# A change to a kernel

A Trainium2 kernel in raw Bass. Each change is traced through the code before it is run; then its result is given, and at the end why.

## The inputs

From the reference program:

~~~python
kernel_name = 'mk_decoder_preln_d1_seqx_r2_241b6b'
~~~

The reference program's inputs, by name, type and shape:

~~~text
x: float32 [8, 224, 512]
ctx_1024: float32 [8, 750, 512]
L0_attn_mask: int32 [2, 1024]
L0_attn_q_w: float32 [512, 512]
L0_attn_q_b: float32 [512]
L0_attn_k_w: float32 [512, 512]
L0_attn_k_b: float32 [512]
L0_attn_v_w: float32 [512, 512]
L0_attn_v_b: float32 [512]
L0_attn_out_w: float32 [512, 512]
L0_attn_out_b: float32 [512]
L0_xattn_Wq: float32 [512, 512]
L0_xattn_bq: float32 [512]
L0_xattn_Wkv: float32 [512, 1024]
L0_xattn_bkv: float32 [1024]
L0_xattn_Wo: float32 [512, 512]
L0_xattn_bo: float32 [512]
L0_ffn_Wr: float32 [8, 512]
L0_ffn_br: float32 [8]
L0_ffn_Wl1: float32 [8, 512, 2048]
L0_ffn_bl1: float32 [8, 2048]
L0_ffn_Wl2: float32 [8, 1024, 512]
L0_ffn_bl2: float32 [8, 512]
L0_ffn_biases_N: float32 [8]
~~~

## The kernel

This version passes the check below. Parts that the changes do not touch are left out, as marked.

~~~python
from contextlib import ExitStack
import numpy as np
import concourse.bass as bass
from concourse import mybir
F32 = mybir.dt.float32
F32R = mybir.dt.float32r
I32 = mybir.dt.int32
U32 = mybir.dt.uint32
ALU = mybir.AluOpType
ACT = mybir.ActivationFunctionType
AX = mybir.AxisListType
P = 128
BANK = 512
B, S, D = 8, 224, 512
CTX = 750
KT = D // P
HEADS, DH = 16, 32
GROUPS = HEADS // 4
QR = S // 2
CR = CTX // 6
TOK = B * S
# ... lines 22 to 24 left out
STEPS = B * GROUPS
DMA = 16
# ... lines 27 to 30 left out
    whole = rows // DMA * DMA
# ... lines 32 to 40 left out
class Core:
    def __init__(self, nc, sems, clears=False):
        self.nc = nc
        self.stack = ExitStack()
        self.lasting = sems
        self.sems = sems.semaphores
# ... lines 47 to 56 left out
    def sb(self, name, shape, dt=F32):
        return self.stack.enter_context(self.nc.sbuf_tensor(name, shape, dt))
    def bank(self, name):
        return self.stack.enter_context(self.nc.psum_tensor(name, [P, BANK], F32))
    def sem(self, name):
        self.sems.append(self.nc.alloc_semaphore(name=name))
        return self.sems[-1]
EXPERTS, HID = 8, 1024
TILES = TOK // QR
STEP_ROWS = P
MOST_STEPS = -(-TOK // STEP_ROWS)
FIRST_TILES = 12
FIRST_STEPS = 3
FIRST_ROWS = FIRST_STEPS * STEP_ROWS
SPOTS = EXPERTS * MOST_STEPS + 1
# ... lines 72 to 75 left out
HCH = 4
HC = HID // HCH
def opening_phase(nc, sems, *, x, ctx, weights, biases, q, k, v, middle, w_raw, xh, k_lin_out, k_hot_out, q_rows_out, first_qk, first_ctx, first_max, ident):
    TT = 4
    N = TT * QR
    CHUNKS = TOK // N
    TB, OB = 3, 5
    RING, VR = 3, 2
    ROWS = 4 * HEADS
    rows_p = "(t p) d -> p t d"
    m_hi, m_lo, c_in, m_b_col = middle
    names = ["wq", "wk", "wv"]
    raw_at = {"wq": 0, "wk": 1, "wv": 0, "wo": 1, "m_wk": 0, "m_wv": 1, "m_wq": 0}
    turn_at, prod_at = {}, {}
    def note(table, *key):
        table[key] = len(table)
# ... lines 92 to 98 left out
    for kk in range(KT):
        note(turn_at, "h", 0, kk)
    note(turn_at, "wq", 1)
    for ch in range(CHUNKS):
# ... lines 103 to 112 left out
    with Core(nc, sems) as c:
        grid_and_q = c.sb("z_grid", [ROWS + 4, CTX])
        lin_and_hot = c.sb("z_k_lin", [ROWS + 4, CTX])
        grid, q_rows = grid_and_q[0:ROWS, :], grid_and_q[ROWS:ROWS + 4, 0:S]
        k_lin, k_hot = lin_and_hot[0:ROWS, :], lin_and_hot[ROWS:ROWS + 4, :]
# ... lines 118 to 122 left out
        w_hi = {n: c.sb(f"p_{n}_hi", [P, KT, D], F32R) for n in names}
# ... lines 124 to 141 left out
        o_bank = [c.bank(f"p_o_bank{i}") for i in range(OB)]
        w_loaded = {n: c.sem(f"p_{n}_loaded") for n in raw_at}
# ... lines 144 to 157 left out
        t_ready = c.sem("p_t_ready")
# ... lines 159 to 162 left out
        o_free = c.sem("p_o_free")
# ... lines 164 to 171 left out
        turn = c.sem("p_turn")
# ... lines 173 to 175 left out
        with nc.Block() as block:
            @block.sync
            def _(sp):
# ... lines 179 to 189 left out
                        sp.dma_start((q if n == "wq" else k)[m, part, :, N * ch:N * ch + N], as_f32(tile[:, i, :])).then_inc(t_stored[i], DMA)
                def store_v(ch, t):
                    sp.wait_ge(o_free, prod_at["wv", ch, t] + 1)
                    sp.sem_inc(turn, 1)
                    r0 = N * ch + QR * t
                    sp.dma_start(v[r0:r0 + QR, :], v_sb[:, t % VR, :]).then_inc(v_stored[t % VR], DMA)
                def load_first():
                    for n in ("m_wv", "m_wq"):
                        sp.wait_ge(w_ready[n], KT)
                    sp.sem_inc(turn, 1)
                    for r, (q_part, k_part) in enumerate(zip(QUERY_PARTS, KEY_PARTS)):
                        rows = slice(DH * r, DH * r + DH)
                        for tile, dram, part in ((first_qk[0], q, q_part), (first_qk[1], k, k_part)):
                            sp.dma_start(as_f32(tile[rows, :, :]), dram[0, part, :, 0:S].rearrange("(h p) t -> p h t", p=DH)).then_inc(first_loaded, DMA)
                for i in range(2):
                    t0 = TT // 2 * i
                    sp.dma_start(xh[:, 0, t0:t0 + TT // 2, :], x[QR * t0:QR * t0 + N // 2, :].rearrange(rows_p, p=QR)).then_inc(x_first_loaded[i], DMA)
                sp.dma_start(w_raw[:, raw_at["wq"], 0, :], weights["wq"][0:P, :]).then_inc(w_first_loaded, DMA)
                sp.dma_start(w_raw[:, raw_at["wq"], 1:KT, :], weights["wq"][P:D, :].rearrange("(k p) n -> p k n", p=P)).then_inc(w_loaded["wq"], DMA)
                load_w("wk")
                for j, n in enumerate(("wq", "wk", "m_wk", "m_wq")):
                    sp.dma_start(b_raw[:, j, :], biases[n].rearrange("(m p) -> p m", p=P),
                                 allow_slow_non_contiguous=True).then_inc(bias_loaded, DMA)
                sp.dma_start(v_bias[:, :], biases["wv"].partition_broadcast(P)).then_inc(bias_loaded, DMA)
                load_w_behind("wv", "wq")
                for ch in range(CHUNKS):
                    for m in range(KT):
                        store_t("wq", ch, m)
                    if ch == 0:
                        load_w_behind("wo", "wk")
                    if ch == 1:
# ... lines 221 to 236 stand in the diff
                for i in range(VR):
                    sp.wait_ge(v_stored[i], CHUNKS * TT // VR * DMA)
            @block.gpsimd
            def _(pool):
                done = [0]
                def then(instruction):
                    done[0] += 1
                    instruction.then_inc(grid_step, 1)
                    pool.wait_ge(grid_step, done[0])
                def load_x(ch):
                    if ch >= 2:
                        pool.wait_ge(t_ready, turn_at["h", ch - 2, KT - 1] + 1)
                        pool.sem_inc(turn, 1)
                    pool.dma_start(xh[:, ch % 2, :, :], x[N * ch:N * ch + N, :].rearrange(rows_p, p=QR)).then_inc(x_loaded[ch % 2], DMA)
                pool.wait_ge(w_loaded["wk"], DMA)
                pool.sem_inc(turn, 1)
# ... lines 253 to 286 left out
            def _(pe):
# ... lines 288 to 351 left out
                def first_scores(hh):
# ... lines 353 to 355 left out
                    rows = slice(0, 3 * DH)
# ... lines 357 to 360 left out
                for ch in range(CHUNKS):
                    for n in ("wq", "wk"):
# ... lines 363 to 366 left out
                    for t in range(TT):
                        project("wv", ch, t)
                        if ch + 1 < CHUNKS:
                            turn_h(ch + 1, t)
                        else:
# ... lines 372 to 377 stand in the diff
                    n = turn_at[key]
                    act.wait_ge(t_ready, n + 1)
                    act.activation(hi, t_bank[n % TB][:, 0:width], ACT.Copy, scale=scale).then_inc(thi_ready, 1)
                def weight_hi(n, part):
                    at = turn_at[n, part]
                    out = w_hi[n][:, :, P * part:P * part + P] if n in BY_ROWS else w_hi[n][:, part:part + 1, :]
                    act.wait_ge(t_ready, at + 1)
                    act.activation(out, t_bank[at % TB][:, :].rearrange("p (k n) -> p k n", k=KT if n in BY_ROWS else 1),
                                   ACT.Copy, scale=QSCALE if n == "wq" else 1.0).then_inc(thi_ready, 1)
                def hidden_hi(ch, kk):
                    turned(("h", ch, kk), hT_hi[:, ch % 2, kk, :], N)
                def middle_hi(n, kk):
                    act.wait_ge(w_loaded[n], DMA)
                    act.activation(w_hi[n][:, kk, :], w_raw[:, raw_at[n], kk, :], ACT.Copy, scale=QSCALE if n == "m_wq" else 1.0).then_inc(whi_ready[n], 1)
# ... lines 392 to 428 left out
            def _(dve):
# ... lines 430 to 540 left out
def constants(nc, sems, ident):
    cleared = sems.enter_context(nc.semaphore("const_cleared"))
    with nc.Block() as block:
        @block.gpsimd
        def _(pool):
            pool.memset(ident[:, :], 0.0).then_inc(cleared, 1)
            pool.wait_ge(cleared, 1)
            pool.affine_select(out=ident[:, :], in_=ident[:, :], compare_op=ALU.not_equal, fill=1.0,
                               base=0, pattern=[[-1, P]], channel_multiplier=1)
def step_parts(first):
    rows = 3 * DH + 4
    return (first[0:rows, 0:4 * S].rearrange("p (h t) -> p h t", h=4),
            first[0:rows, 4 * S:8 * S].rearrange("p (h t) -> p h t", h=4))
def chunk_parts(second):
    n = KT * 4 * CR
    return (second[:, 0:n].rearrange("p (k n) -> p k n", k=KT), second[:, n:2 * n].rearrange("p (k n) -> p k n", k=KT))
def first_parts(first):
# ... lines 558 to 564 stand in the diff
    CU = KT + CT
    UNITS = CHUNKS * CU
    LATE = 5
# ... lines 568 to 570 left out
    SLOTS = 3
# ... lines 572 to 574 left out
    KB = KA + 4
    LIN = CTX - 2 * CR
    rows2 = "(t p) d -> p t d"
    v_parts = len(row_parts(CR))
    w_hi, w_lo, c_in, b_col = middle
# ... lines 580 to 590 left out
    turn_at, prod_at = {}, {}
    def note(table, *key):
        table[key] = len(table)
    for s in range(STEPS):
        for hh in range(4):
# ... lines 596 to 618 left out
    for kk in range(KT):
# ... lines 620 to 625 left out
    with Core(nc, sems, clears=True) as c:
# ... lines 627 to 636 left out
        k_st = c.sb("m_k_st", [KB, SLOTS, 4, S], F32R)
# ... lines 638 to 659 left out
        or_bank = c.bank("m_or_bank")
        t_bank = [c.bank(f"m_t_bank{i}") for i in range(2)]
        o_bank = [c.bank(f"m_o_bank{i}") for i in range(2)]
        cross_bank = [s_bank, *st_bank]
        cross_parts = [first_parts(first), first_parts(second)]
        cross_ready = c.sem("m_cross_ready")
        cross_done = c.sem("m_cross_done")
# ... lines 667 to 675 left out
        t_ready = c.sem("m_t_ready")
# ... lines 677 to 680 left out
        o_free = c.sem("m_o_free")
# ... lines 682 to 697 left out
        k_stored = [c.sem(f"m_k_stored{i}") for i in range(RING)]
        cv_stored = [c.sem(f"m_cv_stored{i}") for i in range(VR)]
# ... lines 700 to 705 stand in the diff
            def _(sp):
                def load_qk(s):
                    b, g, i = s // GROUPS, s % GROUPS, (s - 1) % SLOTS
                    if s > SLOTS:
                        sp.wait_ge(st_ready, 4 * (s - SLOTS + 1))
                        sp.sem_inc(turn, 1)
                    for r, (q_part, k_part) in enumerate(zip(QUERY_PARTS, KEY_PARTS)):
                        rows = slice(DH * r, DH * r + DH)
                        for tile, dram, part in ((q_at[s], q1, q_part), (k_at[s], k1, k_part)):
                            sp.dma_start(as_f32(tile[rows, :, :]), dram[g, part, :, S * b:S * b + S]
                                         .rearrange("(h p) t -> p h t", p=DH)).then_inc(qk_loaded[i], DMA)
                def load_v(s):
                    b, g, i = s // GROUPS, s % GROUPS, s % SLOTS
                    if s >= SLOTS:
                        sp.wait_ge(pv_done, s - SLOTS + 1)
                        sp.sem_inc(turn, 1)
                    sp.dma_start(v_sb[:, i, :, :], v1[S * b:S * b + S, P * g:P * g + P]
                                 .rearrange(rows2, p=QR)).then_inc(v_loaded[i], DMA)
                def store_unit(n):
                    ch, m = unit_of(n)
                    sp.wait_ge(o_free, prod_at["ctx", ch, m] + 1)
# ... lines 727 to 736 left out
                def store_x1(b):
                    sp.wait_ge(o_free, prod_at["out", b, 1] + 1)
                    sp.sem_inc(turn, 1)
                    sp.dma_start(x1[S * b:S * b + S, :].rearrange(rows2, p=QR), x_new[:, :, :]).then_inc(x1_stored, DMA)
                def store_q(b):
                    for m in range(KT):
                        sp.wait_ge(o_free, prod_at["q", b, m] + 1)
                        sp.sem_inc(turn, 1)
                        for part, tile in enumerate((qt_hi, qt_lo)):
                            sp.dma_start(q2[m, part, :, S * b:S * b + S], as_f32(tile[:, m, :])).then_inc(q_stored[m], DMA)
                def load_cross(g, tile):
                    tile_q, tile_k = first_parts(tile)
                    for r, (q_part, k_part) in enumerate(zip(QUERY_PARTS, KEY_PARTS)):
                        rows = slice(DH * r, DH * r + DH)
                        for part_of, dram, part, n in ((tile_q, q2, q_part, S), (tile_k, k2, k_part, CTX)):
                            sp.dma_start(as_f32(part_of[rows, :, :]), dram[g, part, :, 0:n].rearrange("(h p) t -> p h t", p=DH)).then_inc(first_loaded[g], DMA)
                    sp.dma_start(as_f32(tile_k[KA:KA + 4, :, :]), k_lin[g].rearrange("h r c -> r h c")).then_inc(first_loaded[g], DMA)
                    sp.dma_start(as_f32(tile_k[KA + 4:KA + 8, :, :]), k_hot).then_inc(first_loaded[g], DMA)
                    sp.dma_start(as_f32(tile_q[KA:KA + 4, :, :]), q_rows).then_inc(first_loaded[g], DMA)
                load_qk(1)
                load_v(0)
# ... lines 758 to 766 stand in the diff
                    for n in range(unit_begin[s] + 1, unit_begin[s + 1]):
                        store_unit(n)
                    if s == STEPS - 4:
# ... lines 770 to 773 left out
                        sp.sem_inc(turn, 1)
                        load_cross(0, first)
                    if s == STEPS - 2:
                        sp.wait_ge(o_ready, prod_at["ctx", CHUNKS - 2, CU - 1] + 1)
                        sp.sem_inc(turn, 1)
                        load_cross(1, second)
# ... lines 780 to 785 left out
                store_x1(B - 1)
                for n in late_units[2:5]:
# ... lines 788 to 793 stand in the diff
                    sp.wait_ge(cv_stored[i], CHUNKS * CT // VR * v_parts * DMA)
                for m in range(KT):
# ... lines 796 to 798 left out
            def _(pool):
                def load_ctx(ch):
                    if ch > 1:
                        pool.wait_ge(t_ready, turn_at["ctx", ch - 1, KT - 1] + 1)
                        pool.sem_inc(turn, 1)
                    whole = ctx[CN * ch:CN * ch + CN, :].rearrange(rows2, p=CR)
                    for a, z in row_parts(CR):
                        pool.dma_start(c_in[a:z, :, :], whole[a:z, :, :]).then_inc(ctx_loaded, DMA)
                def load_x(b):
                    if b:
                        pool.wait_ge(t_ready, turn_at["h", b - 1, KT - 1] + 1)
                        pool.sem_inc(turn, 1)
# ... lines 811 to 823 left out
                def sums(s, hh):
                    pool.wait_ge(exp_done, 4 * s + hh + 1)
                    if s:
                        pool.wait_ge(pv_done, s)
                    pool.tensor_tensor(prob_sum[:, hh, :], prob[:, hh, 0, :], prob[:, hh, 1, :], ALU.add).then_inc(sum_done, 1)
# ... lines 829 to 860 left out
            def _(pe):
# ... lines 862 to 1030 left out
                turn_h(B - 1, (2, 3))
                cross_scores(11)
                cross_scores(12)
# ... lines 1034 to 1039 stand in the diff
                    n = turn_at[key]
                    act.wait_ge(t_ready, n + 1)
                    act.activation(hi, t_bank[n % 2][:, 0:width], ACT.Copy).then_inc(thi_ready, 1)
                def minus_max(s):
                    n = turn_at["max", s]
                    act.wait_ge(t_ready, n + 1)
                    act.activation(q_at[s][KA:KB, :, :], t_bank[n % 2][0:4, 0:S].unsqueeze(1).broadcast_to([4, 4, S]),
                                   ACT.Copy, scale=-1.0).then_inc(nm_ready, 1)
# ... lines 1048 to 1051 left out
                def keys_hi(n):
                    ch, m = unit_of(n)
                    if m < KT:
# ... lines 1055 to 1058 left out
                        act.activation(kt_hi[:, kk % RING, :], o_bank[u % 2][:, 0:CN], ACT.Identity, bias=b_col[:, 0, m:m + 1]).then_inc(ohi_ready, 1)
                    elif ch + 1 < CHUNKS:
                        turned(("ctx", ch + 1, m - KT), cT_hi[(ch + 1) % 2][:, m - KT, :], CN)
                def queries_hi(b):
                    for m in range(KT):
# ... lines 1064 to 1067 left out
                        act.activation(qt_hi[:, m, :], o_bank[u % 2][:, 0:S], ACT.Identity, bias=b_col[:, 1, m:m + 1]).then_inc(ohi_ready, 1)
# ... lines 1069 to 1079 left out
                act.wait_ge(const_ready, 3)
                last_rows(0)
                for s in range(STEPS):
# ... lines 1083 to 1091 stand in the diff
                        if hh == 3:
                            if s >= 4 and s % 4 == 2:
                                queries_hi(s // 4 - 1)
# ... lines 1095 to 1101 left out
            def _(dve):
# ... lines 1103 to 1210 left out
                cross_maximum(11)
                cross_maximum(12)
# ... lines 1213 to 1219 stand in the diff
    KQ = 3 * DH
    KD = KQ + 4
    KB = KD + 4
    SLOTS = GROUPS
# ... lines 1224 to 1226 left out
    z, pick, mask, before = routing
    rows, x_row, table, table_sb = places["rows"], places["x_row"], places["table"], places["table_sb"]
    w1_raw, w2_raw, w1_hi, w1_lo = (experts[n] for n in ("w1_raw", "w2_raw", "w1_hi", "w1_lo"))
    w2_hi, xT_hi, xT_lo = experts["w2_hi"], experts["xT_hi"], experts["xT_lo"]
    GOES = {20: (0, 8), 28: (8, FIRST_TILES)}
    RANKED = {20: 3, 28: 2}
    MOST = 8
    STORING = 25
# ... lines 1235 to 1238 left out
        table[key] = len(table)
    for hh in range(4):
# ... lines 1241 to 1243 left out
        for hh in range(4):
# ... lines 1245 to 1267 left out
    with Core(nc, sems) as c:
        LOADED = 2
        (q0, k0), (q1, k1), (q2, k2) = first_parts(first), first_parts(second), first_parts(third)
        q_st = [q0, q1, q2, c.sb("a_q_st3", [KB, 4, S], F32R)]
        k_st = [k0, k1, k2, c.sb("a_k_st3", [KB, 4, CTX], F32R)]
# ... lines 1273 to 1282 left out
        row_max = c.sb("a_row_max", [QR, 2, 8])
# ... lines 1284 to 1286 left out
        w_raw = rows
# ... lines 1288 to 1329 left out
        w_hi = c.sb("a_w_hi", [P, KT, D], F32R)
# ... lines 1331 to 1333 left out
        or_bank = [c.bank(f"a_or_bank{i}") for i in range(2)]
# ... lines 1335 to 1338 left out
        const_ready = c.sem("a_const_ready")
        d_ready = c.sem("a_d_ready")
# ... lines 1341 to 1347 stand in the diff
        x_loaded = c.sem("a_x_loaded")
        xb_ready = c.sem("a_xb_ready")
# ... lines 1350 to 1371 left out
        turn = c.sem("a_turn")
# ... lines 1373 to 1379 left out
        w2hi_ready, t_ready, xhi_ready, t_free = signals["w2hi_ready"], signals["t_ready"], signals["xhi_ready"], signals["t_free"]
# ... lines 1381 to 1384 left out
        with nc.Block() as block:
            @block.sync
            def _(sp):
                def load_qk(s):
                    b, g, i = s // GROUPS, s % GROUPS, s % SLOTS
                    if s >= SLOTS:
                        sp.wait_ge(st_ready, st_at["s", s - SLOTS, 3, RP - 1] + 1)
                        sp.sem_inc(turn, 1)
                    for r, (q_part, k_part) in enumerate(zip(QUERY_PARTS, KEY_PARTS)):
                        rows = slice(DH * r, DH * r + DH)
                        sp.dma_start(as_f32(q_st[i][rows, :, :]), q[g, q_part, :, S * b:S * b + S]
                                     .rearrange("(h p) t -> p h t", p=DH)).then_inc(qk_loaded[i], DMA)
                        sp.dma_start(as_f32(k_st[i][rows, :, :]), k[g, k_part, :, CTX * b:CTX * b + CTX]
                                     .rearrange("(h p) t -> p h t", p=DH)).then_inc(qk_loaded[i], DMA)
                def load_v(s):
                    b, g, i = s // GROUPS, s % GROUPS, s % SLOTS
                    if s >= SLOTS:
                        sp.wait_ge(pv_done, s - SLOTS + 1)
                        sp.sem_inc(turn, 1)
                    tiles = v[CTX * b:CTX * b + CTX, P * g:P * g + P].rearrange("(t p) d -> p t d", p=CR)
                    for p0, p1 in row_parts(CR):
                        sp.dma_start(v_sb[p0:p1, i, :, :], tiles[p0:p1, :, :]).then_inc(v_loaded[i], DMA)
# ... lines 1407 to 1410 left out
                def store_h(b):
                    sp.wait_ge(h_ready, 2 * (b + 1))
                    sp.sem_inc(turn, 1)
                    sp.dma_start(h_out[S * b:S * b + S, :].rearrange(rows2, p=QR), xh[b % 2][:, :, :]).then_inc(h_stored, DMA)
                def load_rows(i):
                    sp.dma_start(as_f32(k_st[i][KQ:KD, :, :]), k_lin[i].rearrange("h r c -> r h c")).then_inc(rows_loaded[i], DMA)
                    sp.dma_start(as_f32(k_st[i][KD:KB, :, :]), k_hot).then_inc(rows_loaded[i], DMA)
                    sp.dma_start(as_f32(q_st[i][KQ:KD, :, :]), q_rows).then_inc(rows_loaded[i], DMA)
                def load_expert(s):
                    sp.wait_ge(st_ready, st_at["s", s, 3, RP - 1] + 1)
                    sp.sem_inc(turn, 1)
                    n = s - (STEPS - SLOTS)
                    if n < 2:
                        for q in (2 * n, 2 * n + 1):
                            for half in range(2):
                                sp.dma_start(w1_raw[:, q, :, half, :], w1[0, :, HID * half + HC * q:HID * half + HC * q + HC]
                                             .rearrange("(k p) n -> p k n", p=P)).then_inc(w1_loaded[q], DMA)
                    else:
                        for q in range(HCH):
                            sp.dma_start(w2_raw[:, q, :, :], w2[0, HC * q:HC * q + HC, :]
                                         .rearrange("(t p) d -> p t d", p=P)).then_inc(w2_loaded[q], DMA)
                load_v(0)
                for i in range(LOADED, SLOTS):
# ... lines 1434 to 1455 stand in the diff
                            sp.dma_start(own, places["zeros"][:, :]).then_inc(zeros_stored, DMA)
                        sp.dma_start(table.rearrange("(p n) c -> p (n c)", p=P), places["zeros"][:, 0:2 * SPOTS]).then_inc(zeros_stored, DMA)
# ... lines 1458 to 1463 left out
                sp.wait_ge(entries_stored, 2 * FIRST_TILES * DMA)
                sp.sem_inc(turn, 1)
                sp.dma_start(table_sb[:, 0:FIRST_STEPS, :], table.rearrange("(p n) c -> p n c", p=P)[:, 0:FIRST_STEPS, :]).then_inc(table_loaded, DMA)
# ... lines 1467 to 1472 left out
            def _(pool):
                done = [0]
                def then(instruction):
                    done[0] += 1
                    instruction.then_inc(const_step, 1)
                    pool.wait_ge(const_step, done[0])
# ... lines 1479 to 1491 left out
                def sums(s, heads=range(4)):
                    w = s % 2
                    if s >= 2 and 0 in heads:
                        pool.wait_ge(pv_done, s - 1)
                    for hh in heads:
                        pool.wait_ge(st_free, st_at["s", s, hh, 1] + 1)
                        pool.tensor_tensor(part_sum[w][:, hh, :, :], prob[w][:, hh, 0:2, :], prob[w][:, hh, 2:4, :], ALU.add).then_inc(sum_done, 1)
                        if s < STORING:
                            pool.wait_ge(st_free, st_at["s", s, hh, 2] + 1)
                            pool.wait_ge(sum_done, sums_before(s) + 2 * hh + 1)
                            pool.tensor_tensor(part_sum[w][:, hh, :, :], part_sum[w][:, hh, :, :], prob[w][:, hh, 4:6, :], ALU.add).then_inc(sum_done, 1)
# ... lines 1503 to 1534 left out
                def fetch(st):
                    pool.wait_ge(x_row_ready, st + 1)
                    pool.sem_inc(turn, 1)
                    pool.indirect_dma_start(rows[:, st, :], None, first_h,
                                            bass.IndirectOffsetOnAxis(ap=x_row[:, st:st + 1], axis=0)).then_inc(row_loaded[st], DMA)
# ... lines 1540 to 1546 left out
                then(pool.iota(row_max[:, :, 0:2], pattern=[[-QR, 2], [0, 2]], base=0, channel_multiplier=-1, **exact))
                then(pool.memset(row_max[:, :, 2:4], -1.0))
# ... lines 1549 to 1552 left out
                then(pool.memset(before[:, 0, :], 0.0))
                pool.sem_inc(const_ready, 1)
                place_constants()
# ... lines 1556 to 1564 stand in the diff
                        if s == STORING + 4:
                            store_entries(1, 0, 2)
                        if s == STEPS - 2:
# ... lines 1568 to 1583 left out
                pool.wait_ge(h_stored, FIRST_TILES // 2 * DMA)
# ... lines 1585 to 1587 left out
            def _(pe):
                def s_next(*key):
                    n = s_at[key]
                    if n >= SB:
                        pe.wait_ge(s_free, n - SB + 1)
                    return s_bank[n % SB]
                def st_next(*key):
                    n = st_at[key]
# ... lines 1596 to 1601 stand in the diff
                    if hh == 0 and n == 0:
                        uses = s // SLOTS if i < LOADED else s // SLOTS + 1
                        if uses:
# ... lines 1605 to 1615 stand in the diff
                        units = [(t * FAR, t, LIN, CTX) for t in range(2)]
                    for col, t, k0, k1 in units:
                        last = pe.matmul(bank[0:QR, col:col + k1 - k0], q_st[i][0:KD, hh, QR * t:QR * t + QR], k_st[i][0:KD, hh, k0:k1],
                                         start=(col == 0), stop=(n < 2), skip_group_check=True)
                    if n == 2:
                        last = pe.matmul(bank[0:QR, FAR - QR:FAR + QR], d_hi[0:QR, hd, 0:QR], rel_q[:, :, :].rearrange("p t n -> p (t n)"),
                                         start=False, stop=True, skip_group_check=True)
                    last.then_inc(s_ready, 1)
# ... lines 1624 to 1636 stand in the diff
                        last = pe.matmul(bank[0:CR, S * e:S * e + S], k_st[i][:, hh, CR * t:CR * t + CR], q_st[i][:, hh, :],
                                         start=(e == 0), stop=not far, skip_group_check=True)
                    if far:
                        out, r = bank[0:CR, QR:QR + S], rel_k[:, :, :].rearrange("p t n -> p (t n)")
                        last = pe.matmul(out, d_hi[0:CR, hd, 0:CR], r, start=False, stop=(hd % 2 == 1), skip_group_check=True)
                        if hd % 2 == 0:
# ... lines 1643 to 1652 stand in the diff
                def values(s):
                    i, w = s % SLOTS, s % 2
                    bank = or_bank[w]
# ... lines 1656 to 1693 left out
                def ranks(s):
                    t0, t1 = GOES[s]
# ... lines 1696 to 1755 left out
                pe.wait_ge(of_ready, STEPS)
                pe.wait_ge(row_loaded[0], DMA)
# ... lines 1758 to 1765 stand in the diff
                    n = st_at["max", s]
                    act.wait_ge(st_ready, n + 1)
# ... lines 1768 to 1786 left out
                def score_exp(s):
                    t0, t1 = GOES[s]
                    act.wait_ge(exp_in, 1 if t0 == 0 else 2)
                    act.activation(e[:, 0:t1 - t0, :], zs[:, 0:t1 - t0, :], ACT.Exp).then_inc(exp_out, 1)
                def diagonals(g, heads=range(4)):
                    if g:
                        act.wait_ge(dlo_ready, 2 * g)
                    for hd in (4 * g + hh for hh in heads):
                        if hd % 2 == 0:
                            act.activation(d_f[:, hd % 4 // 2, :], ident[:, :], ACT.Copy, scale=-slope(hd))
                        act.activation(d_hi[:, hd, :], ident[:, :], ACT.Copy, scale=-slope(hd)).then_inc(d_ready, 1)
# ... lines 1798 to 1806 left out
                for s in range(-1, STEPS):
                    for hh in range(4):
                        if s == -1 and hh == 1:
                            diagonals(3)
# ... lines 1811 to 1817 stand in the diff
                        if s == 29 and hh == 1:
                            score_exp(28)
# ... lines 1820 to 1846 left out
            def _(dve):
                done = [0]
                def then(instruction):
                    done[0] += 1
                    instruction.then_inc(chain, 1)
                    dve.wait_ge(chain, done[0])
# ... lines 1853 to 1918 left out
                def choose(b0, b1, part):
                    t0, n = 2 * b0, 2 * (b1 - b0)
# ... lines 1921 to 1928 left out
                    elif part == 1:
# ... lines 1930 to 1932 left out
                    elif part == 2:
                        then(dve.tensor_copy(top_f[:, 0:n, :], top_i[:, 0:n, :]))
                        for j in range(2):
                            last = dve.tensor_tensor(pick[j][:, tiles, :], iota_e[:, 0:n, :], top_f[:, 0:n, j].unsqueeze(2).broadcast_to(TE), ALU.is_equal)
                        then(last)
# ... lines 1938 to 1945 stand in the diff
                    n = t1 - t0
                    TE = [QR, n, EXPERTS]
                    go = 0 if t0 == 0 else 1
                    if part == 0:
# ... lines 1950 to 1952 left out
                        if t1 == FIRST_TILES:
                            then(dve.tensor_scalar(pad[:, :], bank[0:1, n * EXPERTS:n * EXPERTS + 1], float(FIRST_ROWS), -1.0, ALU.min, ALU.mult))
                            then(dve.scalar_tensor_tensor(before[0:1, t1, 0:1], pad[:, :], float(FIRST_ROWS), before[0:1, t1, 0:1], ALU.add, ALU.add))
                        dve.tensor_tensor(row[:, 0:n, :], bank[0:QR, 0:n * EXPERTS].rearrange("p (t e) -> p t e", e=EXPERTS),
                                          places["first_slot"][:, :].unsqueeze(1).broadcast_to(TE), ALU.add).then_inc(s_free, 1)
# ... lines 1958 to 1974 left out
                def weights(s, part):
                    t0, t1 = GOES[s]
# ... lines 1977 to 2095 left out
def moe_phase(nc, sems, *, routing, places, experts, signals, h, w1, w2, b1, b2, ident, out):
    N = TILES - FIRST_TILES
    TE = [QR, N, EXPERTS]
    HT = HC // P
    z, pick, mask, before = routing
    rows, x_row, table, table_sb = places["rows"], places["x_row"], places["table"], places["table_sb"]
# ... lines 2102 to 2105 left out
    with Core(nc, sems, clears=True) as c:
# ... lines 2107 to 2122 left out
        over = c.sb("d_over", [P, EXPERTS, MOST_STEPS])
# ... lines 2124 to 2160 left out
        w2hi_ready, t_ready, xhi_ready, t_free = signals["w2hi_ready"], signals["t_ready"], signals["xhi_ready"], signals["t_free"]
# ... lines 2162 to 2198 left out
        with nc.Block() as block:
            @block.sync
            def _(sp):
# ... lines 2202 to 2255 left out
            def _(pe):
                def turn(st, slot, uses):
# ... lines 2258 to 2280 left out
                def down(st, q, slot):
# ... lines 2282 to 2285 left out
                    for t in range(HT):
                        first, end = q == 0 and t == 0, q == HCH - 1 and t == HT - 1
# ... lines 2288 to 2313 left out
            def _(act):
                def turn(st, slot):
# ... lines 2316 to 2388 left out
            def _(pool):
# ... lines 2390 to 2471 left out
            def _(dve):
                def turn(st, slot):
# ... lines 2474 to 2532 left out
                def then(instruction):
                    done[0] += 1
                    instruction.then_inc(chain, 1)
                    dve.wait_ge(chain, done[0])
# ... lines 2537 to 2614 left out
def build(nc, d, out):
# ... lines 2616 to 2618 left out
    x, ctx = d["x"].rearrange(flat), d["ctx_1024"].rearrange(flat)
    q1, k1, q2 = (scratch(n, [GROUPS, 2, P, TOK]) for n in ("q1", "k1", "q2"))
    k2, v2 = scratch("k2", [GROUPS, 2, P, B * CTX]), scratch("v2", [B * CTX, D])
    v1, x1 = (scratch(n, [TOK, D]) for n in ("v1", "x1"))
    k_lin, k_hot, q_rows = scratch("k_lin", [GROUPS, 4, 4, CTX]), scratch("k_hot", [4, 4, CTX]), scratch("q_rows", [4, 4, S])
    h = scratch("h_moe", [TOK + STEP_ROWS, D])
    table = scratch("place_table", [STEP_ROWS * SPOTS, 2])
    a, c, f = "L0_attn_", "L0_xattn_", "L0_ffn_"
    with Lasting() as sems:
        ident = sems.enter_context(nc.sbuf_tensor("ident", [P, P], F32))
        constants(nc, sems, ident)
        routing = (sems.enter_context(nc.sbuf_tensor("r_z", [QR, TILES, EXPERTS], F32)),
                   [sems.enter_context(nc.sbuf_tensor(f"r_pick{j}", [QR, TILES, EXPERTS], F32)) for j in range(2)],
                   sems.enter_context(nc.sbuf_tensor("r_mask", [QR, TILES, EXPERTS], F32)),
                   sems.enter_context(nc.sbuf_tensor("r_before", [QR, TILES + 1, EXPERTS], F32)))
        row_max = sems.enter_context(nc.sbuf_tensor("m_row_max", [QR, 2, 4], F32))
        part_max = sems.enter_context(nc.sbuf_tensor("part_max", [QR, 2, 4, 2, 2], F32))
        with ExitStack() as three:
            with ExitStack() as early:
                w_raw = early.enter_context(nc.sbuf_tensor("p_w_raw", [P, 2, KT, D], F32))
                xh = early.enter_context(nc.sbuf_tensor("p_xh", [QR, 2, 4, D], F32))
            with ExitStack() as early:
                w1_raw = early.enter_context(nc.sbuf_tensor("e_w1_raw", [P, HCH, KT, 2, HC], F32))
# ... lines 2642 to 2662 stand in the diff
                      "own_row": lasting("l_own_row", [P, 1]), "first_slot": lasting("l_first_slot", [QR, EXPERTS]),
                      "iota_m": lasting("l_iota_m", [P, EXPERTS, MOST_STEPS]), "iota_s": lasting("l_iota_s", [1, MOE_STEPS, EXPERTS])}
            with ExitStack() as split:
                w1_hi, w1_lo = {}, {}
                for part, q in ((w1_hi, 0), (w1_lo, 0), (w1_hi, 1), (w1_lo, 1), (w1_hi, 2), (w1_hi, 3), (w1_lo, 2), (w1_lo, 3)):
                    part[q] = split.enter_context(nc.sbuf_tensor(f"e_w1_{'hi' if part is w1_hi else 'lo'}{q}", [P, KT, 2, HC], F32R))
                w2_hi = split.enter_context(nc.sbuf_tensor("e_w2_hi", [P, HCH, HC // P, D], F32R))
                xT_hi, xT_lo = (split.enter_context(nc.sbuf_tensor(f"e_xT_{part}", [P, 2, KT, P], F32R)) for part in ("hi", "lo"))
            experts = {"w1_raw": w1_raw, "w2_raw": w2_raw, "w1_hi": w1_hi, "w1_lo": w1_lo, "w2_hi": w2_hi, "xT_hi": xT_hi, "xT_lo": xT_lo}
            sem = lambda name: nc.alloc_semaphore(name=name)
            signals = {"w1_loaded": [sem(f"e_w1_loaded{q}") for q in range(HCH)], "w2_loaded": [sem(f"e_w2_loaded{q}") for q in range(HCH)],
# ... lines 2674 to 2680 stand in the diff
            moe_phase(nc, sems, routing=routing, places=places, experts=experts, signals=signals, h=h, ident=ident, out=out,
                      w1=d[f + "Wl1"], w2=d[f + "Wl2"], b1=d[f + "bl1"], b2=d[f + "bl2"])
def kernel(**inputs):
# ... lines 2684 to 2687 left out
    order = np.concatenate([np.arange(key, key + n) for _, n, key, _ in KEY_RUNS])
# ... lines 2689 to 2692 left out
    rows = run_bass_kernel_spmd(nc, [arrays], core_ids=[0]).results[0]["out"]
    return rows[STEP_ROWS:].reshape(B, S, D)
~~~

## The check

Each version is built for the chip and then run in the instruction-level simulator with its race detector on. The run must end, and the outputs must be finite and agree with the reference within bounds. A version can fail by a data race, a semaphore race, a deadlock, NaN or inf, wrong values, a read of memory that it has not written, or a refusal by the build. The simulator fills memory that was never written with NaN and refuses most reads of bytes that still belong to an earlier tile. The race detector takes semaphore waits and drains, with what follows from them, as order. Queue order serves between TensorE's matmuls and transposes, except in the row-tile case below; on another engine it does not order a compute instruction's write after an earlier compute instruction's read, whatever the distance. It also counts as data races, when nothing orders them, two engines on one PSUM bank and 32-partition quadrant, reads included; two matmuls from different row tiles of one tiling mode into one bank and quadrant; and two Pool instructions in which different Q7 cores both read or both write the same 16 partitions, the cores being counted from each operand's start partition. A wait on an engine's compute instruction covers its earlier compute instructions. Most reads of SBUF or PSUM bytes last written under another tensor's name are refused, padding included.

## Change 1, to the kernel above

~~~diff
--- before.py
+++ after.py
@@ -221,16 +221,16 @@
                         load_w_behind("m_wv", "wo")
                     for m in range(KT):
                         store_t("wk", ch, m)
+                    if ch == CHUNKS - 1:
+                        load_first()
+                    for t in range(TT):
+                        store_v(ch, t)
                     if ch == 0:
                         load_w_behind("m_wk", "wv")
                     if ch == 1:
                         sp.wait_ge(w_ready["m_wk"], KT)
                         sp.sem_inc(turn, 1)
                         load_w("m_wq")
-                    if ch == CHUNKS - 1:
-                        load_first()
-                    for t in range(TT):
-                        store_v(ch, t)
                 sp.wait_ge(first_loaded, 6 * DMA)
                 for i in range(RING):
                     sp.wait_ge(t_stored[i], len(range(i, 2 * CHUNKS * KT, RING)) * 2 * DMA)
@@ -372,6 +372,10 @@
                             turn_ctx(t)
                         for hh in scores_at(ch, t):
                             first_scores(hh)
+                n = len(prod_at)
+                pe.wait_ge(o_free, n - OB + 1)
+                for _ in range(8):
+                    pe.matmul(o_bank[n % OB][:, :], w_hi["wv"][:, 0, 0:P], w_hi["wv"][:, 0, :], start=True, stop=True)
             @block.scalar
             def _(act):
                 def turned(key, hi, width, scale=1.0):
@@ -558,7 +562,7 @@
     rows = 3 * DH + 8
     return (first[0:rows, 0:4 * S].rearrange("p (h t) -> p h t", h=4),
             first[0:rows, 4 * S:4 * (S + CTX)].rearrange("p (h t) -> p h t", h=4))
-def middle_phase(nc, sems, *, x, ctx, middle, biases, q1, k1, v1, k2, v2, q2, x1, k_lin, k_hot, q_rows, first, second, part_max, row_max, ident):
+def middle_phase(nc, sems, *, x, ctx, middle, biases, q1, k1, v1, k2, v2, q2, x1, k_lin, k_hot, q_rows, first, second, w_cross, w_cross_in, part_max, row_max, ident):
     CT = 4
     CN = CT * CR
     CHUNKS = B * CTX // CN
@@ -700,6 +704,7 @@
         q_stored = [c.sem(f"m_q_stored{i}") for i in range(KT)]
         x1_stored = c.sem("m_x1_stored")
         first_loaded = [c.sem(f"m_first_loaded{i}") for i in range(2)]
+        w_cross_loaded = c.sem("m_w_cross_loaded")
         turn = c.sem("m_turn")
         with nc.Block() as block:
             @block.sync
@@ -758,9 +763,17 @@
                 sp.dma_start(v_bias[:, :], biases["wv"].partition_broadcast(P)).then_inc(bias_loaded, DMA)
                 load_v(1)
                 sp.dma_start(out_bias[:, :], biases["wo"].partition_broadcast(P)).then_inc(bias_loaded, DMA)
+                load_qk(2)
                 for s in range(STEPS):
-                    if s + 2 < STEPS:
+                    if s == 0:
+                        load_qk(3)
+                    elif 1 < s < STEPS - 2:
                         load_qk(s + 2)
+                    if s == STEPS - 1:
+                        sp.wait_ge(t_ready, turn_at["ctx", CHUNKS - 1, KT - 1] + 1)
+                        sp.sem_inc(turn, 1)
+                        for kk in range(KT):
+                            sp.dma_start(w_cross[:, kk, :], w_cross_in[P * kk:P * kk + P, :]).then_inc(w_cross_loaded, DMA)
                     store_unit(unit_begin[s])
                     if s + 2 < STEPS:
                         load_v(s + 2)
@@ -788,6 +801,7 @@
                     store_unit(n)
                 store_q(B - 1)
                 sp.wait_ge(first_loaded[1], 9 * DMA)
+                sp.wait_ge(w_cross_loaded, KT * DMA)
                 for i in range(RING):
                     sp.wait_ge(k_stored[i], CHUNKS * KT // RING * 2 * DMA)
                 for i in range(VR):
@@ -1034,6 +1048,9 @@
                 project_q(B - 1)
                 for n in range(13, 16):
                     cross_scores(n)
+                pe.wait_ge(cross_done, 14)
+                for _ in range(10):
+                    pe.matmul(cross_bank[16 % 3][:, :], w_hi["wq"][:, 0, 0:P], w_hi["wq"][:, 0, :], start=True, stop=True)
             @block.scalar
             def _(act):
                 def turned(key, hi, width):
@@ -1083,9 +1100,11 @@
                     for hh in range(4):
                         if s == 0 and hh:
                             last_rows(hh)
+                        if s < 2 and hh == 0:
+                            minus_max(s)
                         if unit_at(s, hh) is not None:
                             keys_hi(unit_at(s, hh))
-                        if hh == 0:
+                        if s > 1 and hh == 0:
                             minus_max(s)
                         if hh == 0 and s >= 4 and s % 4 == 1:
                             root(s // 4 - 1)
@@ -1213,7 +1232,7 @@
                 queries_lo(B - 1)
                 for n in range(13, 16):
                     cross_maximum(n)
-def cross_phase(nc, sems, *, q, k, v, x1, k_lin, k_hot, q_rows, first, second, third, w_out, b_out, w_route, b_route, choice_bias, x2, h_out, own_rows, first_h, routing, places, experts, signals, part_max, w1, w2, ident):
+def cross_phase(nc, sems, *, q, k, v, x1, k_lin, k_hot, q_rows, first, second, third, b_out, w_route, b_route, choice_bias, x2, h_out, own_rows, first_h, routing, places, experts, signals, part_max, w1, w2, ident):
     NK, RP = CTX // CR, 3
     LIN = (NK - 2) * CR
     FAR = CTX - LIN
@@ -1341,7 +1360,6 @@
         dlo_ready = c.sem("a_dlo_ready")
         qk_loaded = [c.sem(f"a_qk_loaded{i}") for i in range(SLOTS)]
         v_loaded = [c.sem(f"a_v_loaded{i}") for i in range(SLOTS)]
-        w_loaded = c.sem("a_w_loaded")
         wr_loaded = c.sem("a_wr_loaded")
         small_loaded = c.sem("a_small_loaded")
         bias_loaded = c.sem("a_bias_loaded")
@@ -1434,22 +1452,19 @@
                     load_rows(i)
                     load_qk(i)
                     load_v(i - 1)
-                for s in (SLOTS, SLOTS + 1):
-                    load_qk(s)
-                    load_v(s - 1)
                 sp.dma_start(wr_raw[:, :], w_route).then_inc(wr_loaded, DMA)
-                sp.dma_start(w_raw[:, :, :], w_out.rearrange("(k p) n -> p k n", p=P)).then_inc(w_loaded, DMA)
-                for s in range(2, STEPS):
+                for s in range(STEPS):
                     if s + SLOTS < STEPS:
                         load_qk(s + SLOTS)
                         load_v(s + SLOTS - 1)
                     elif s + SLOTS == STEPS:
                         load_v(STEPS - 1)
-                    if s == 2:
+                    if s == 3:
                         sp.dma_start(out_bias[:, :], b_out.partition_broadcast(P)).then_inc(bias_loaded, DMA)
+                    if s == 5:
                         sp.dma_start(r_bias[:, :], b_route.partition_broadcast(QR)).then_inc(small_loaded, DMA)
                         sp.dma_start(c_bias[:, :], choice_bias.partition_broadcast(QR)).then_inc(small_loaded, DMA)
-                    if s == SLOTS:
+                    if s == 12:
                         sp.wait_ge(zeros_ready, 1)
                         sp.sem_inc(turn, 1)
                         for own in own_rows:
@@ -1556,9 +1571,10 @@
                 sums(0)
                 for s in range(STEPS):
                     if s >= 4 and s % 4 == 0:
-                        sums(s + 1, range(0, 2))
+                        heads = 1 if s + 1 < STORING else 2
+                        sums(s + 1, range(0, heads))
                         split_o(s - 1)
-                        sums(s + 1, range(2, 4))
+                        sums(s + 1, range(heads, 4))
                     else:
                         if s + 1 < STEPS - 1:
                             sums(s + 1)
@@ -1596,6 +1612,12 @@
                     if n >= SB:
                         pe.wait_ge(st_free, n - SB + 1)
                     return st_bank[n % SB]
+                def keep_clock(bank, n):
+                    for _ in range(n):
+                        pe.matmul(bank[:, :], w_hi[:, 0, 0:P], w_hi[:, 0, :], start=True, stop=True)
+                def keep_clock_early(bank, n, s):
+                    for _ in range(n):
+                        pe.matmul(bank[:, 0:LIN], k_st[s][0:KD, 0, 0:P], k_st[s][0:KD, 0, 0:LIN], start=True, stop=True)
                 def first_scores(s, hh, n):
                     i = s % SLOTS
                     hd = i * 4 + hh
@@ -1605,11 +1627,13 @@
                             pe.wait_ge(qk_loaded[i], uses * (6 * DMA))
                         if LOADED <= s < SLOTS:
                             pe.wait_ge(rows_loaded[s], 3 * DMA)
+                    bank = s_next("s", s, hh, n)
                     if s == 0 and n == 2:
+                        if hh == 0:
+                            keep_clock_early(bank, 4, 0)
                         pe.wait_ge(rest_ready, 1)
                     if s < SLOTS and n == 2:
                         pe.wait_ge(d_ready, hd + 1)
-                    bank = s_next("s", s, hh, n)
                     if n < 2:
                         units = [(0, n, 0, LIN)]
                     else:
@@ -1624,13 +1648,15 @@
                 def second_scores(s, hh, u):
                     i = s % SLOTS
                     hd = i * 4 + hh
+                    bank = st_next("s", s, hh, u)
                     if hh == 0 and u == 0:
+                        if s < 2:
+                            keep_clock_early(bank, 3, s)
                         pe.wait_ge(st_free, st_at["max", s] + 1)
                     if s == 0 and u == RP - 1:
                         pe.wait_ge(rest_ready, 2)
                     if s < SLOTS and u == RP - 1 and hd % 2 == 0:
                         pe.wait_ge(dlo_ready, hd // 2 + 1)
-                    bank = st_next("s", s, hh, u)
                     far = u == RP - 1
                     for e in range(2):
                         t = 2 * u + e
@@ -1643,10 +1669,14 @@
                             last = pe.matmul(out, d_lo[0:CR, hd // 2, 0:CR], r, start=False, stop=True, skip_group_check=True)
                     last.then_inc(st_ready, 1)
                 def turn_max(s):
+                    bank = st_next("max", s)
+                    if s < 2:
+                        keep_clock_early(bank, 6 - 3 * s, s)
+                    elif s == 31:
+                        keep_clock(bank, 4)
                     pe.wait_ge(max_ready, s + 1)
                     if s == 0:
                         pe.wait_ge(rel_ready, 3)
-                    bank = st_next("max", s)
                     for t in range(2):
                         last = pe.transpose(bank[0:8, QR * t:QR * t + QR], row_max[:, t, :], ident[0:QR, 0:QR])
                     last.then_inc(st_ready, 1)
@@ -1758,8 +1788,10 @@
                 for kk in range(KT):
                     last = pe.transpose(or_bank[1][:, P * kk:P * kk + P], rows[:, 0, P * kk:P * kk + P], ident[:, :])
                 last.then_inc(t_ready, 1)
+                keep_clock(or_bank[0], 10)
                 turn_h(B - 1)
                 route(B - 1)
+                keep_clock(or_bank[0], 8)
             @block.scalar
             def _(act):
                 def query_rows(s):
@@ -1811,7 +1843,6 @@
                         if s == 3:
                             if hh == 0:
                                 act.wait_ge(dlo_ready, HEADS // 2)
-                                act.wait_ge(w_loaded, DMA)
                             act.activation(w_hi[:, hh, :], w_raw[:, hh, :], ACT.Copy).then_inc(whi_ready, 1)
                         if s == 23 and hh == 1:
                             score_exp(20)
@@ -1938,8 +1969,13 @@
                     elif part == 3:
                         then(dve.tensor_tensor(mask[:, tiles, :], pick[0][:, tiles, :], pick[1][:, tiles, :], ALU.add))
                     else:
-                        for t in range(t0, t0 + n):
-                            then(dve.tensor_tensor(before[:, t + 1, :], before[:, t, :], mask[:, t, :], ALU.add))
+                        if t0 + n <= FIRST_TILES:
+                            for t in range(t0, t0 + n):
+                                last = dve.tensor_reduce(before[:, t + 1, :], mask[:, 0:t + 1, :].rearrange("p t e -> p e t"), AX.X, ALU.add)
+                            then(last)
+                        else:
+                            for t in range(t0, t0 + n):
+                                then(dve.tensor_tensor(before[:, t + 1, :], before[:, t, :], mask[:, t, :], ALU.add))
                         dve.sem_inc(chosen, 1)
                 def slots(s, part):
                     t0, t1 = GOES[s]
@@ -2642,21 +2678,25 @@
                 w2_raw = early.enter_context(nc.sbuf_tensor("e_w2_raw", [P, HCH, HC // P, D], F32))
             first = three.enter_context(nc.sbuf_tensor("first", [P, 2 * KT * D], F32R))
             second = three.enter_context(nc.sbuf_tensor("second", [P, 2 * KT * D], F32R))
+            with ExitStack() as early:
+                l_rows = early.enter_context(nc.sbuf_tensor("l_rows", [P, 4, D], F32))
             with ExitStack() as both:
                 kept = lambda name, shape, dt=F32: both.enter_context(nc.sbuf_tensor(name, shape, dt))
+                c_in = kept("m_c_in", [CR, 4, D])
                 middle = ({n: kept(f"m_{n}_hi", [P, KT, D], F32R) for n in ("wk", "wv", "wo", "wq")},
                           {n: kept(f"m_{n}_lo", [P, KT, D], F32R) for n in ("wk", "wv", "wo", "wq")},
-                          kept("m_c_in", [CR, 4, D]), kept("m_b_col", [P, 2, KT]))
+                          c_in, kept("m_b_col", [P, 2, KT]))
                 opening_phase(nc, sems, x=x, ctx=ctx, ident=ident, middle=middle, w_raw=w_raw, xh=xh, q=q1, k=k1, v=v1, first_qk=step_parts(first), first_ctx=chunk_parts(second), first_max=row_max, k_lin_out=k_lin, k_hot_out=k_hot, q_rows_out=q_rows,
                               weights={"wq": d[a + "q_w"], "wk": d[a + "k_w"], "wv": d[a + "v_w"], "wo": d[a + "out_w"],
                                        "m_wk": d[c + "Wkv"][:, 0:D], "m_wv": d[c + "Wkv"][:, D:2 * D], "m_wq": d[c + "Wq"]},
                               biases={"wq": d[a + "q_b"], "wk": d[a + "k_b"], "wv": d[a + "v_b"], "m_wk": d[c + "bkv"][0:D], "m_wq": d[c + "bq"]})
                 middle_phase(nc, sems, x=x, ctx=ctx, ident=ident, middle=middle, q1=q1, k1=k1, v1=v1, k2=k2, v2=v2, q2=q2, x1=x1,
                              part_max=part_max, row_max=row_max, k_lin=k_lin, k_hot=k_hot, q_rows=q_rows, first=first, second=second,
-                             biases={"wv": d[c + "bkv"][D:2 * D], "wo": d[a + "out_b"]})
+                             w_cross=l_rows, w_cross_in=d[c + "Wo"], biases={"wv": d[c + "bkv"][D:2 * D], "wo": d[a + "out_b"]})
+            three.enter_context(nc.sbuf_tensor("l_rows_space", [P, 4, D], F32))
             third = three.enter_context(nc.sbuf_tensor("third", [P, 2 * KT * D], F32R))
             lasting = lambda name, shape, dt=F32: three.enter_context(nc.sbuf_tensor(name, shape, dt))
-            places = {"table": table, "rows": lasting("l_rows", [P, 4, D]), "x_row": lasting("l_x_row", [P, 2], U32),
+            places = {"table": table, "rows": l_rows, "x_row": lasting("l_x_row", [P, 2], U32),
                       "table_sb": lasting("l_table", [P, SPOTS, 2]), "zeros": lasting("l_zeros", [P, D]),
                       "ones": lasting("l_ones", [QR, P]), "earlier": lasting("l_earlier", [QR, QR]),
                       "lower": lasting("l_lower", [P, EXPERTS + 1, EXPERTS]), "token": lasting("l_token", [QR, TILES]),
@@ -2674,7 +2714,7 @@
                        "x_loaded": [sem(f"e_x_loaded{i}") for i in range(2)], "w1hi_ready": sem("e_w1hi_ready"),
                        "w1_ready": sem("e_w1_ready"), "x_row_ready": sem("e_x_row_ready"),
                        "w2hi_ready": sem("e_w2hi_ready"), "t_ready": sem("e_t_ready"), "xhi_ready": sem("e_xhi_ready"), "t_free": sem("e_t_free")}
-            cross_phase(nc, sems, q=q2, k=k2, v=v2, x1=x1, part_max=part_max, k_lin=k_lin, k_hot=k_hot, q_rows=q_rows, first=first, second=second, third=third, w_out=d[c + "Wo"], b_out=d[c + "bo"],
+            cross_phase(nc, sems, q=q2, k=k2, v=v2, x1=x1, part_max=part_max, k_lin=k_lin, k_hot=k_hot, q_rows=q_rows, first=first, second=second, third=third, b_out=d[c + "bo"],
                         w_route=d[f + "Wr"], b_route=d[f + "br"], choice_bias=d[f + "biases_N"], x2=out[STEP_ROWS:STEP_ROWS + TOK, :], h_out=h[STEP_ROWS:STEP_ROWS + TOK, :],
                         own_rows=[t[0:STEP_ROWS, :] for t in (h, out)], first_h=h[0:STEP_ROWS + QR * FIRST_TILES, :], routing=routing, places=places,
                         experts=experts, signals=signals, w1=d[f + "Wl1"], w2=d[f + "Wl2"], ident=ident)
~~~

### Trace

1. The diff, in order.
- Opening sync: the `m_wk` and `m_wq` loads move behind `store_v`; `load_first` stays before it.
- Opening PE: 8 spare matmuls into `o_bank[n % OB]` after an `o_free` wait.
- Middle signature and semaphore: `w_cross`, `w_cross_in`, `w_cross_loaded`.
- Middle sync: `load_qk(2)` moves out ahead of the loop and `load_qk(3)` moves earlier; at s=31 four DMAs write `w_cross`; an end wait is added.
- Middle PE: 10 spare matmuls into `cross_bank[1]`. Middle ACT: `minus_max` comes first for s<2.
- Cross: `w_out` and `w_loaded` go; loads are regrouped; biases come later; Pool `sums` are split differently; `keep_clock` helpers; bank waits move up; ACT loses its `w_loaded` wait; DVE prefix sums become `tensor_reduce`.
- Build: `l_rows` is allocated after `second` and released; `m_c_in` is taken first in `both`; `l_rows_space` is taken before `third`; `places["rows"]` becomes `l_rows`.

2. Opening loads. CHUNKS = 1792/448 = 4. At ch=0 the `m_wk` load now follows `store_v(0, 0..3)`, each waiting for `prod_at["wv", 0, t] + 1`. Could ACT sit in `middle_hi("m_wk")`, waiting for `w_loaded`, before those products are evacuated? Its call sites are left out, so no cycle can be shown. `load_first` at ch=3 still waits for `w_ready` of `m_wv` and `m_wq`, both loads issued by ch=1.

3. Opening spare matmuls. The bank index n % 5 was last used by product n-5, and `pe.wait_ge(o_free, n - OB + 1)` covers its evacuation. Operands are F32R [128,128] and [128,512], output one full bank of 512 fp32. Legal.

4. Middle `load_qk`. Before: 2 at s=0, 3 at s=1, 4 at s=2. Now: 2 ahead, 3 at s=0, none at s=1, 4 at s=2, and last 31 at s=29, since `s < STEPS - 2` is s<30. Slots (s-1)%3 give 1, 2 for steps 2 and 3, each unused before. Step 4 still waits for `st_ready >= 8`. Every step is loaded once.

5. Middle spare matmuls. 16 % 3 = 1, last filled by `cross_scores(13)`; `cross_done >= 14` covers maxima 0 to 13. `cross_scores(14)` and `(15)` use banks 2 and 0. Closed.

6. The `w_cross` load. `l_rows` is [P,4,512] fp32 = 8192 bytes per partition; `m_c_in` is [CR,4,512], also 8192, at the same offset. The DMA would overwrite `c_in`, so its last transposes must be done: `sp.wait_ge(t_ready, turn_at["ctx", CHUNKS - 1, KT - 1] + 1)` waits for exactly the last chunk's last turn. The end wait `w_cross_loaded, KT * DMA` = 64 matches four DMAs. The bytes are written under `l_rows` and read in cross as `w_raw = rows`, the same tensor. The removed `w_loaded` wait is covered by that end wait.

7. Cross sync. Steps 4 and 5 were loaded before the loop; now s=0 and s=1 do `load_qk(4), load_v(3)` and `load_qk(5), load_v(4)`. The same series results. `wr_raw` now comes earlier. Bias and zero stores are only later; their waits count the same DMAs.

8. Cross helpers. `keep_clock_early(bank, ...)` runs after the bank wait, before the real `start=True` product, on the same engine, so queue order serves. It reads `k_st[s][0:KD, 0, ...]`; for s=0 and 1 these are `first` and `second`, loaded in the middle phase, whose end waits include `first_loaded[1]`. In `turn_max(s)` at s<2 the same rows are read. LIN = 500 columns fits in a bank.

9. DVE prefix. `before[t+1]` = sum of `mask[0..t]` with `before[0]` zero for tiles up to 12. Small counts are exact, and the group with t0=8, ending at 12, is equally the full sum if its tiles lie in `mask`. `then(last)` waits for the last, and DVE completes in order. Values agree.

10. Build layout, in bytes per partition from the base of `three`. `e_w1_raw` is 4·4·2·256·4 = 32768, at 0 to 32K. `e_w2_raw`, in the same `early` stack, is 4·2·512·4 = 16384, at 32K to 48K. That stack closes, so `first` (2·4·512·4 = 16384) takes 0 to 16K and `second` 16K to 32K. The old `third` took 32K to 48K and the old `l_rows` started at 48K.

Does the code confirm this overlay? `load_expert` at n=0 fills `w1_raw` q 0 and 1 (16K) after step 28, the last use of `first`; n=1 fills the next 16K after `second`; n=2 fills all of `w2_raw` after step 30, the last use of `third`. The match is exact.

11. The new layout. `l_rows` sits at 32K to 40K, then `l_rows_space` holds the same range, and `third` sits at 40K to 56K. `e_w2_raw` is still 32K to 48K. So `l_rows` now shares every byte with `w2_raw[:, 0:2]`: `rows[:, 0:2]` with q=0, `rows[:, 2:4]` with q=1. `l_rows_space` keeps later tensors out but does not move the released `e_w2_raw`.

12. Does time separate them? The early use, `w_out` in `rows`, is consumed around s=3, long before the expert load at s=30. The late use does not separate: after s=30 SP writes `w2_raw[:, q]` with `then_inc(w2_loaded[q], DMA)`. Near the end of cross, `fetch(st)` does `pool.indirect_dma_start(rows[:, st, :], ...)`. Its printed waits are `x_row_ready` and, before it, `h_stored`; neither is `w2_loaded` or `w2hi_ready`. PE then reads `rows[:, 0, ...]` after `row_loaded[0]`. The gather lands on expert 0's q=0 weights.

13. Could a consumer have finished with `w2_raw` first? `w2_loaded` and `w2hi_ready` are passed to the moe phase, and `w2_hi` is kept in `experts`, with no low part. The converting lines are left out. In moe both tensors are handed on again, for eight experts through one raw buffer and token rows for many steps. The printed names give no order between the row gathers and the weights' loads or reads. The Trainium skill's page on DMA (Bandwidth & Descriptors) says that nothing orders DMAs across engines except the completion semaphore.

14. Weighing. Steps 2 to 9 show no fault in the printed lines. Step 11 is certain overlap, in conflict from the first gather. The likely first report is an unordered write by the gather against the `w2` load or a split reading `w2_raw`: a data race. If an unseen wait orders that pair, the read of `w2_raw` would meet bytes last written under `l_rows`, a refusal of the stale-memory kind. The forecast is a data race on SBUF between `l_rows` and `e_w2_raw`.

Verdict before the run: it fails with a data race (chance of passing: 6 in 100).

### Result

The version failed with a data race.

~~~text
RaceCondition: Single-core race (core 0)
WRITE(e_w2_raw) without proper synchronization with prior op WRITE(l_rows) that updates a_x_loaded to 128, but this WRITE only waited on a_x_loaded >= 112 since its last clear or decrement (36 increments before that are not counted). Both are SDMA packets (numbered per (queue, engine) ring, over the whole run, in the order their producers registered them): prior is packets on SWDGE queue 0 (qPoolDynamic) engines 0,1,2,3,4,5,6,7,8,9,10,11,12,13,14,15 (#55 on engine 0); current is packets on HWDGE queue of SP (qSPDynamicHW) engines 0,1,2,3,4,5,6,7,8,9,10,11,12,13,14,15 (#886 on engine 0): differ [cut]
Prior Instruction I-10210 :  PL DMACopy out=[dt.float32@l_rows_set+1024:[[2048, 112], [512, 2], [1, 512]]] in=[dt.float32@x1_set+802816:[[512, 112], [57344, 2], [1, 512]]] queue=qPoolDynamic mode=Copy oob_is_err=True cce_op=AluOpType.bypass single_packet=False ant_dge_precooked=False  update:S[a_x_loaded]+=16
Current Instruction I-9426 :  SP DMACopy out=[dt.float32@e_w2_raw_set+1024:[[4096, 128], [512, 2], [1, 512]]] in=[dt.float32@L0_ffn_Wl2_set+131072:[[512, 128], [65536, 2], [1, 512]]] queue=qSPDynamicHW mode=Copy oob_is_err=True cce_op=AluOpType.bypass single_packet=False ant_dge_precooked=True  update:S[e_w2_loaded1]+=16
~~~

## Trying a fix

Step 11 found it. The last `x1` load, taking `a_x_loaded` to 128, fills `l_rows` from element 1024; the `e_w2_raw` load from element 1024, ordered only at 112, hits those bytes. The repair must return `third` to 32K and put `l_rows` with `m_c_in` at 48K.

~~~diff
--- before.py
+++ after.py
@@ -2680,9 +2680,12 @@
             second = three.enter_context(nc.sbuf_tensor("second", [P, 2 * KT * D], F32R))
             with ExitStack() as early:
+                early.enter_context(nc.sbuf_tensor("third_space", [P, 2 * KT * D], F32R))
                 l_rows = early.enter_context(nc.sbuf_tensor("l_rows", [P, 4, D], F32))
             with ExitStack() as both:
                 kept = lambda name, shape, dt=F32: both.enter_context(nc.sbuf_tensor(name, shape, dt))
+                kept_hi = {n: kept(f"m_{n}_hi", [P, KT, D], F32R) for n in ("wk", "wv")}
                 c_in = kept("m_c_in", [CR, 4, D])
-                middle = ({n: kept(f"m_{n}_hi", [P, KT, D], F32R) for n in ("wk", "wv", "wo", "wq")},
+                kept_hi.update({n: kept(f"m_{n}_hi", [P, KT, D], F32R) for n in ("wo", "wq")})
+                middle = (kept_hi,
                           {n: kept(f"m_{n}_lo", [P, KT, D], F32R) for n in ("wk", "wv", "wo", "wq")},
                           c_in, kept("m_b_col", [P, 2, KT]))
@@ -2694,6 +2697,6 @@
                              part_max=part_max, row_max=row_max, k_lin=k_lin, k_hot=k_hot, q_rows=q_rows, first=first, second=second,
                              w_cross=l_rows, w_cross_in=d[c + "Wo"], biases={"wv": d[c + "bkv"][D:2 * D], "wo": d[a + "out_b"]})
+            third = three.enter_context(nc.sbuf_tensor("third", [P, 2 * KT * D], F32R))
             three.enter_context(nc.sbuf_tensor("l_rows_space", [P, 4, D], F32))
-            third = three.enter_context(nc.sbuf_tensor("third", [P, 2 * KT * D], F32R))
             lasting = lambda name, shape, dt=F32: three.enter_context(nc.sbuf_tensor(name, shape, dt))
             places = {"table": table, "rows": l_rows, "x_row": lasting("l_x_row", [P, 2], U32),
~~~

`third_space` covers 32K to 48K, so `l_rows` takes 48K to 56K, past `e_w2_raw`. Two high weights of 8K each put `m_c_in` on the same 8K, so the `t_ready` wait still guards the `w_cross` load. Totals and the starts of later tensors are unchanged. The remaining risk is a fault later than the reported one, for example in the closing `keep_clock` products or the moe phase, whose lines are mostly left out. Chance of passing: 88 in 100.

The patched version passed the check.

The pass confirms that the overlap was the fault and that no later fault shows in the simulator; the patched version was not run on a chip. The patch cures it: the bytes are apart, and no wait is added. The "must" above is too strong: the reported race needs only that `l_rows` and `e_w2_raw` share no bytes, and this layout is one that does so. It gives up nothing of the change: the early `w_cross` load stays, over `m_c_in`. The spare matmuls and the other hunks passed together, so none is proven alone.

## Why change 1 failed

The rule that decides the case is the check's: two DMAs that write the same bytes must be ordered. The Trainium skill's page on DMA (Bandwidth & Descriptors) has the kernel order such a pair by a wait on the first DMA's completion semaphore before the second is issued. Before the change this pair needed no wait, because `third` lay over `e_w2_raw` and `rows` started above it, at 49152 bytes. A chip could corrupt x1 rows or expert weights (not run).

The trace in hindsight. Steps 10 and 11 decided it: the byte layout puts `l_rows` on the first half of `e_w2_raw`, and the message's equal offsets confirm it. Step 12 goes straight from the `w_out` use to the gathers and misses the x1 loads into `rows`. Step 14 is false in "in conflict from the first gather": the reported partner is the last batch's x1 load, earlier than the gathers. Its forecast that the gather would be in the first report was wrong for the same reason. Step 13 leaned on left-out converting lines, step 2 on left-out call sites. The stale-read alternative of step 14 belongs to the same overlap, which the patched version does not have. The pass of the patched version, which keeps the other hunks, settles step 2's doubt about ACT for the simulator.

To carry over. When a tensor's place in a stack of released allocations moves, add up the bytes of every tensor taken from an earlier released stack, and check each write and read of the moved tensor, intermediate loads included, against the uses of those whose bytes it now shares.
